# A change to a kernel

A Trainium2 kernel in raw Bass. Each change is traced through the code before it is run; then its result is given, and at the end why.

## The inputs

From the reference program:

~~~python
kernel_name = 'mk_gnn_preln_d4_gnn_r16_3c1c4b'
~~~

The reference program's inputs, by name, type and shape:

~~~text
x: float32 [3125, 128]
src: int32 [100000]
dst: int32 [100000]
edge_type_16: int32 [100000]
edge_weight: float32 [100000]
L0_gnn_W1: float32 [128, 128]
L0_gnn_a_src1: float32 [4, 32]
L0_gnn_a_dst1: float32 [4, 32]
L0_gnn_b1: float32 [128]
L0_gnn_W2: float32 [128, 128]
L0_gnn_a_src2: float32 [4, 32]
L0_gnn_a_dst2: float32 [4, 32]
L0_gnn_b2: float32 [128]
L1_gnn_weights: float32 [4, 128, 128]
L2_gnn_Wself1: float32 [128, 128]
L2_gnn_Wneigh1: float32 [128, 128]
L2_gnn_b1: float32 [128]
L2_gnn_Wself2: float32 [128, 128]
L2_gnn_Wneigh2: float32 [128, 128]
L2_gnn_b2: float32 [128]
L2_gnn_Wself3: float32 [128, 128]
L2_gnn_Wneigh3: float32 [128, 128]
L2_gnn_b3: float32 [128]
L2_gnn_Wskip1: float32 [128, 128]
L2_gnn_Wskip2: float32 [128, 128]
L2_gnn_g1: float32 [128]
L2_gnn_beta1: float32 [128]
L2_gnn_g2: float32 [128]
L2_gnn_beta2: float32 [128]
L2_gnn_g3: float32 [128]
L2_gnn_beta3: float32 [128]
L2_gnn_a1: float32 []
L2_gnn_a2: float32 []
L2_gnn_a3: float32 []
L3_gnn_edge_emb_W: float32 [16, 32]
L3_gnn_msg_W: float32 [128, 160]
L3_gnn_msg_b: float32 [128]
L3_gnn_upd_W: float32 [128, 128]
L3_gnn_upd_b: float32 [128]
L3_gnn_ln_g: float32 [128]
L3_gnn_ln_b: float32 [128]
~~~

## The kernel

This version passes the check below. Parts that the changes do not touch are left out, as marked.

~~~python
from contextlib import ExitStack
import concourse.bass as bass
from concourse import mybir
F32 = mybir.dt.float32
BF16 = mybir.dt.bfloat16
I32 = mybir.dt.int32
ALU = mybir.AluOpType
ACT = mybir.ActivationFunctionType
AX = mybir.AxisListType
N = 3125
D = 128
E = 100000
# ... lines 13 to 15 left out
TP = 128
# ... lines 17 to 19 left out
NP = CH * CW
AQ = 4
AW = NP // AQ
AH = AW // 2
RW = 2 * NP // TP
TL = NP - (NT - 1) * TP
XL = N - (NT - 1) * TP
# ... lines 27 to 33 stand in the diff
HOT = 4 * GM
TW, TN = 112, 28
HB = 12
HALF = [slice(0, HB * TP), slice(HB * TP, NP)]
ABSENT = 1e30
assert TW * TN == NP and NCH % (4 * GM) == 0 and NCH >= EC + NT - 1
assert TS * NT == N and 0 < XL <= TL <= TP and 0 < EL <= EC and EC % (2 * GB) == 0 and EC % (4 * GM) == 0 and NT == 1 + 3 * 7 + 3
def rows_of(t):
    return TL if isinstance(t, int) and t == NT - 1 else TP
# ... lines 43 to 75 left out
def turns(eng, first, last, per, body, order=None, ordered=0, after=None):
    start = order.n if order else 0
    with eng.Fori(first, last) as i:
        if order:
            order.off = (i - first) * ordered
        for u in range(per):
            body(i * per + u, u, False)
        if after:
            after(i - first)
    if order:
        assert order.n == start + ordered
        order.n, order.off = start + ordered * (last - first), 0
def steps(eng, g, body, order=None, ordered=0):
    for i in range(2):
        body(i, i, True)
    turns(eng, 1, EC // g // 2, 2, body, order, 2 * ordered)
def halves(eng, body):
    for t in (0, slice(1, NT - 1), NT - 1):
        if isinstance(t, int):
# ... lines 95 to 99 left out
                    body(i, u)
def group(i, g):
    return slice(g * i, g * i + g) if isinstance(i, int) else bass.ds(i * g, g)
class EdgeSteps:
    def __init__(self, g, areas, dt, upto, ones, loaded, rows, eq_done, summed, targets, copied, added):
# ... lines 105 to 119 stand in the diff
                 out):
    with ExitStack() as ctx:
        def sb(name, shape, dt=F32):
            return ctx.enter_context(nc.sbuf_tensor(name, shape, dt))
        sems = {}
        def S(name):
            if name not in sems:
                sems[name] = ctx.enter_context(nc.semaphore(name))
            return sems[name]
        edge_d = nc.dram_tensor("edge_weight_and_count", [NP * NP + JUNK, 2], F32).ap()
        edge_m = edge_d[0:NP * NP, :].rearrange("(n d) k -> n (d k)", d=NP)
# ... lines 131 to 135 left out
        rec_d = nc.dram_tensor("sorted_edges", [TP * NCH, 2], I32).ap()
        fm = sb("feature_major", [128, 9 * NP])
        def arr(k):
            return fm[:, k * NP:(k + 1) * NP]
        X, Dinv, H, Sf, Df, P0, P1, P2, P3 = (arr(k) for k in range(9))
        seg = fm[0:TP, 5 * NP:9 * NP].rearrange("p (h n) -> p h n", h=HEADS)
        tiles = sb("tiles", [128, 10176])
        A = [tiles[0:TP, s * NP:(s + 1) * NP] for s in range(3)]
        pair = [tiles[:, u * 3200:u * 3200 + 2 * (HALF[u].stop - HALF[u].start)].rearrange("p (n k) -> p n k", k=2)
                for u in range(2)]
        mask = [tiles[:, 6400 + u * 1600:6400 + u * 1600 + HALF[u].stop - HALF[u].start] for u in range(2)]
        NM = sb("node_major", [TP, NT, D])
        edges = sb("edges", [TP, 3, EC], I32)
# ... lines 149 to 151 left out
        def mat(name):
            if name not in mats:
                k = len(mats)
                assert k < 22
                mats[name] = consts[:, k * 128:(k + 1) * 128]
            return mats[name]
        cols = sb("columns", [128, 64])
        col_at = {}
        def col(name):
            if name not in col_at:
                col_at[name] = len(col_at)
                assert len(col_at) <= 64
# ... lines 164 to 171 left out
        ident, mean_m, ones_m, block_m = mat("ident"), mat("mean"), mat("ones"), mat("block")
        zeros = sb("zeros", [TP, 512])[:, :]
        junk_i = sb("junk_i", [TP, GB], I32)
        junk_f = sb("junk_f", [TP, GB])
        U = [tiles[:, s * NP:(s + 1) * NP].rearrange("p (h n) -> p h n", h=HEADS) for s in range(3)]
        hp = [tiles[:, 3 * NP + s * 256:3 * NP + (s + 1) * 256].rearrange("p (g n) -> p g n", g=2) for s in range(3)]
        den = sb("attention_sum", [128, AW])
        def accs(q):
            a = P2[:, 2 * AW:4 * AW] if q < 2 else fm[:, 3 * NP:3 * NP + 2 * AW]
            return a.rearrange("p (g n) -> p g n", g=2)
        rows = fm[0:TP, 3 * NP:7 * NP].rearrange("p (s k h n) -> p s k h n", s=2, k=2, h=HEADS)
        parts = [rows[0:3, s, 1, 0, :].bitcast(BF16).rearrange("p (h n) -> p h n", h=2) for s in range(2)]
        turned_rows = den[0:HEADS * NT, 0:3 * TP].rearrange("p (k n) -> p k n", k=3)
        row_rest = den[0:2 * NT, 3 * TP:4 * TP]
# ... lines 186 to 199 stand in the diff
        ws = sb("value_slot", [TP, 2, GB, 4], BF16)
        vs = sb("sum_slot", [TP, 2, GB, 4])
        pay = sb("weight_and_count", [TP, 2, GB, 2])
        jk = sb("junk_step", [TP, 2, GB])
        idx = sb("target", [TP, 2, GB], I32)
        same = sb("same_key", [TP, 2, GB])
        gs = sb("gather_index", [TP, GS, GM], I32)
        wrec = sb("copies_then_records", [TP, 2 * NCH])
        rec = wrec[:, :].bitcast(I32).rearrange("p (c k) -> p c k", k=2)
# ... lines 209 to 212 left out
        place_slot = sb("place_slot", [TP, 2, GB], I32)
        rec_slot = sb("record_slot", [TP, 2, GB, 2], I32)
        totals, prefix, chunks, starts = (sb(f"bucket_{n}", [TP, NT]) for n in ("totals", "prefix", "chunks", "starts"))
        chunks_i = sb("bucket_chunks_i", [TP, NT], I32)
        tile_at = sb("tile_of_chunk", [1, NCH], I32)
        lane_row = sb("lane_row", [TP, TP])
        bucket, mark, count, place = (fm[0:TP, 8 * NP + k * EC:8 * NP + (k + 1) * EC] for k in range(4))
        lane = edges[:, :, :].rearrange("p k c -> p (k c)")[:, 0:NCH].bitcast(F32)
        TR = fm[0:TW, 3 * NP:3 * NP + TYPES * D].rearrange("p (k n) -> p k n", k=TYPES)
        tab = [a.rearrange("p (t n) -> p t n", t=TN)
               for a in (tiles[0:TW, 0:TN * D], tiles[0:TW, TN * D:2 * TN * D], fm[0:TW, 9 * NP - TN * D:9 * NP])]
        msg_x = fm[0:TW, 5 * NP:5 * NP + TN * D].rearrange("p (t n) -> p t n", t=TN)
        hot = tiles[0:TP, 0:3 * HOT * TP].rearrange("p (s b n) -> p s b n", s=3, b=HOT)
        msg = tiles[0:TP, 2 * TN * D:2 * TN * D + GS * GM * D].rearrange("p (s b n) -> p s b n", s=GS, b=GM)
        assert 2 * TN * D + GS * GM * D <= 3 * NP and GS == 8 and TURNS % 2 and 3 * HOT * TP <= TN * D
# ... lines 228 to 237 left out
        PS = ctx.enter_context(nc.psum_tensor("PS", [128, CH + 1, 512], F32))
        BIG, SM = PS[:, 0:CH, :], PS[:, CH, :]
        big = BIG[:, :, 0:CW]
        bigT = BIG[:, :, :].rearrange("p b (q n) -> p (b q) n", n=128)
        flat = BIG[:, :, :].rearrange("p b n -> p (b n)")
# ... lines 243 to 250 stand in the diff
            return a[:, q * AW:(q + 1) * AW]
        def two(a):
            return a.rearrange("p (u n) -> p u n", u=2)
        def ch(a):
            return a.rearrange("p (b n) -> p b n", b=CH)
# ... lines 256 to 284 left out
        @block.sync
        def _(sp):
            full = (NT - 1) * TP
            sp.dma_start(NM[:, 0:NT - 1, :], x[0:full, :].rearrange("(t p) n -> p t n", p=TP)).then_inc(S("x_loaded"), 16)
            sp.dma_start(NM[0:XL, NT - 1, :], x[full:, :]).then_inc(S("x_loaded"), 16)
            sp.wait_ge(S("zero_tile"), 1)
# ... lines 291 to 299 stand in the diff
                    n = rows_of(t)
                    sp.dma_start(A[s][0:n, :], matrix[cols_of(t), :]).then_inc(S(f"tile_in{s}"), 16)
                sweep(sp, k, body)
            def counts_out(t, u):
                sp.wait_ge(S("count_copied"), t * 2 + (u + 1))
                sp.dma_start(count_m[cols_of(t), HALF[u]], copy_out[u][0:rows_of(t), :]).then_inc(S("count_out"), 16)
# ... lines 306 to 314 left out
            def stream_pairs(layer, out):
                def body(t, u):
                    if not (isinstance(t, int) and t == 0):
# ... lines 318 to 322 left out
                    sp.dma_start(pair[u][0:n], edge_m[cols_of(t), 2 * HALF[u].start:2 * HALF[u].stop].rearrange("p (n k) -> p n k", k=2)
# ... lines 324 to 335 left out
            def load_rows(q):
                cut = slice(q * AW, (q + 1) * AW)
                for part, r in ((rows[:, q % 2, 0, :, :], slice(0, HEADS)), (rows[:, q % 2, 1, 2:HEADS, :], slice(HEADS + 2, 2 * HEADS))):
                    sp.dma_start(part, rows_d[r, cut].unsqueeze(0).to_broadcast([TP, r.stop - r.start, AW])).then_inc(S(f"rows_in{q % 2}"), 16)
# ... lines 340 to 351 left out
            def own_weights(layer):
                sp.wait_ge(S("self_out"), 16 * (layer + 1))
                for h in range(HEADS):
                    sp.dma_start(P3[HC * h:HC * h + HC, :], rows_d[2 * HEADS + h:2 * HEADS + h + 1, 0:NP].to_broadcast([HC, NP])).then_inc(S("self_in"), 16)
            def attention(layer):
# ... lines 357 to 359 left out
                for q in range(AQ):
                    m = AQ * layer + q
                    base = NT * m
                    def body(t, c, k):
                        n = rows_of(t)
                        sp.wait_ge(S("hp_free"), t + (base + 1))
                        features = NM[0:n, t, :] if isinstance(t, int) else NM[:, bass.ds(t, 1), :].rearrange("p o n -> p (o n)")
# ... lines 367 to 370 left out
                        if isinstance(t, int) and t == 1 and q == 0:
                            load_rows(1)
                            own_weights(layer)
                        if isinstance(t, int) and t == 0 and 0 < q < AQ - 1:
# ... lines 375 to 378 left out
                        if isinstance(t, int) and t == 20 and q:
# ... lines 380 to 382 left out
            sp.wait_ge(S("edges_cleared"), 16 * (2 * NT + 1))
            sp.wait_ge(S("records_cleared"), 16)
# ... lines 385 to 404 left out
            for s in range(2):
                sp.wait_ge(S(f"records_sorted{s}"), 8 * EC)
            sp.dma_start(wrec[:, :].bitcast(I32), rec_d.rearrange("(p c) k -> p (c k)", p=TP)).then_inc(S("records_loaded"), 16)
# ... lines 408 to 413 left out
            sp.wait_ge(S("out_written"), 16)
        @block.gpsimd
        def _(pool):
            o = Order(pool, S("pool_order"))
            for k, pad in enumerate((NP - 1, NP - 1, 0)):
# ... lines 419 to 425 stand in the diff
            o(nc.gpsimd.memset(s1[:, :], 0.0))
            o(nc.gpsimd.memset(d1[:, :], 0.0))
            o(nc.gpsimd.memset(smax[:, :, :], 0.0))
            for m in (ident, block_m):
                o(nc.gpsimd.memset(m, 0.0))
# ... lines 431 to 435 left out
            o(nc.gpsimd.memset(upto[:, :], 1.0))
            o(nc.gpsimd.affine_select(out=ident, in_=ident, compare_op=ALU.not_equal, fill=1.0,
                                      base=0, pattern=[[-1, 128]], channel_multiplier=1))
            o(nc.gpsimd.affine_select(out=upto[:, :], in_=upto[:, :], compare_op=ALU.is_ge, fill=0.0, base=0,
                                      pattern=[[1, TP]], channel_multiplier=-1))
            o(nc.gpsimd.tensor_copy(upto_b[:, :], upto[:, :]))
# ... lines 442 to 445 left out
            o(nc.gpsimd.iota(junk_i[:, 0:GB], pattern=[[TP, GB]], base=NP * NP, channel_multiplier=1))
            pool.nop().then_inc(S("consts_made"), 1)
            pool.wait_ge(S("edges_cleared"), 16 * (2 * NT + 1))
            def scatter(i, s, first):
                pool.wait_ge(S("edge_targets"), i + 1)
                if not (first and s == 0):
                    pool.wait_ge(S("counts_added"), i * (16 * GB))
                pool.nop(nofuse=True)
                for a in range(GB):
                    nc.gpsimd.indirect_dma_start(
                        out=edge_d, out_offset=bass.IndirectOffsetOnAxis(ap=idx[:, s, a:a + 1], axis=0),
                        in_=pay[:, s, a, :], in_offset=None, bounds_check=NP * NP + JUNK - 1,
                        compute_op=ALU.add).then_inc(S("counts_added"), 16)
            steps(pool, GB, scatter)
            pool.wait_ge(S("counts_added"), 16 * EC)
            pool.nop().then_inc(S("count_done"), 1)
            pool.wait_ge(S("records_cleared"), 16)
            pool.wait_ge(S("places_made"), 1)
            def sort_edges(i, s, first):
                if not first:
                    pool.wait_ge(S(f"records_sorted{s}"), i * (8 * GB) - 8 * GB * s)
                    pool.nop(nofuse=True)
                o(nc.gpsimd.tensor_copy(place_slot[:, s, :], dstI[:, group(i, GB)]))
                o(nc.gpsimd.tensor_copy(rec_slot[:, s, :, :], edges[:, 0:3:2, group(i, GB)].rearrange("p k c -> p c k")))
                pool.nop(nofuse=True)
                for a in range(GB):
                    nc.gpsimd.indirect_dma_start(
                        out=rec_d, out_offset=bass.IndirectOffsetOnAxis(ap=place_slot[:, s, a:a + 1], axis=0),
                        in_=rec_slot[:, s, a, :], in_offset=None, bounds_check=TP * NCH - 1).then_inc(S(f"records_sorted{s}"), 16)
            steps(pool, GB, sort_edges, o, 2)
            for s in range(3):
                pool.wait_ge(S(f"table_out{s}"), 16 * ((TYPES + 2 - s) // 3))
            def gather(s):
                for a in range(GM):
# ... lines 480 to 482 left out
            for s in range(GS):
                pool.wait_ge(S("gather_index"), s + 1)
                gather(s)
            with pool.Fori(1, TURNS // 2) as i:
                for s in range(GS):
                    pool.wait_ge(S("gather_index"), i * GS + (s + 1))
                    pool.wait_ge(S("messages_summed"), i * GS + (s + 1 - GS))
                    pool.nop(nofuse=True)
                    gather(s)
            for s in range(4):
                pool.wait_ge(S("gather_index"), TURNS // 2 * GS + (s + 1))
                pool.wait_ge(S("messages_summed"), TURNS // 2 * GS + (s + 1 - GS))
                gather(s)
        @block.tensor
        def _(pe):
            pe.nop().then_inc(S("tile_free"), 3)
            pe.nop().then_inc(S("hp_free"), 3)
            def mm(out_ap, lhsT, rhs, start=True, stop=True):
                return nc.tensor.matmul(out_ap, lhsT, rhs, start=start, stop=stop)
            def product(terms, ready, done, by_chunk=None):
                for sem, v in ready:
                    pe.wait_ge(S(sem), v)
                for b in range(CH):
                    if by_chunk:
                        pe.wait_ge(S(by_chunk[0]), by_chunk[1] + b + 1)
                    for j, (w, a) in enumerate(terms):
                        last = mm(big[:, b, :], w, chunk(a, b), j == 0, j == len(terms) - 1)
# ... lines 510 to 515 left out
            def to_node_major(a, ready, strided=False):
                for sem, v in ready:
                    pe.wait_ge(S(sem), v)
                for t in range(NT):
                    n = TS if strided else rows_of(t)
                    nodes = slice(t, N, NT) if strided else slice(t * TP, t * TP + n)
                    last = nc.tensor.transpose(bigT[0:n, t, :], a[:, nodes], ident)
                last.then_inc(S("turned"), 1)
            def to_feature_major(ready):
                for sem, v in ready:
                    pe.wait_ge(S(sem), v)
                for t in range(NT):
# ... lines 528 to 557 stand in the diff
                    pe.wait_ge(S("group_copied"), NG * k + g)
                for t in tiles_of(g):
                    n = rows_of(t)
                    last = nc.tensor.transpose(SM[0:n, (t % 4) * TP:(t % 4 + 1) * TP], SOURCE[k][:, t * TP:t * TP + n], ident)
                last.then_inc(S("group_turned"), 1)
            def aggregate(k):
                turn_group(k, 0)
                for t in range(NT):
# ... lines 566 to 570 left out
                    for b in range(CH):
                        if t == 0:
                            pe.wait_ge(S("part_ready"), CH * k + b + 1)
                        last = mm(big[:, b, :], NM[0:n, t, :], A[s][0:n, b * CW:(b + 1) * CW], t == 0, t == NT - 1)
# ... lines 575 to 579 left out
            def degree(t, u):
                pe.wait_ge(S("count_copied"), t * 2 + (u + 1))
                first, stop = isinstance(t, int) and t == 0, isinstance(t, int) and t == NT - 1
                n = rows_of(t)
                for b in half_banks[u]:
                    w = min(512, NP - b * 512)
                    last = mm(BIG[:, b, 0:w], ones_m[0:n, :], copy_out[u][0:n, b * 512 - HALF[u].start:b * 512 - HALF[u].start + w],
                              first, stop)
                last.then_inc(S("deg_used"), 1)
            def turn_weights(t, u):
                pe.wait_ge(S(f"pair_in{u}"), t * 16 + 16 * (NT + 1))
                if not (isinstance(t, int) and t == 0):
# ... lines 592 to 595 left out
                for d in range(u * HB, NT if u else HB):
                    w = rows_of(d)
                    at = (d - u * HB) * TP
                    last = nc.tensor.transpose(bigT[0:w, d, 0:n], pair[u][0:n, at:at + w, 0], ident[0:n, 0:n])
# ... lines 600 to 602 left out
            for layer in range(2):
                W = mat("W1") if layer == 0 else mat("W2")
                if layer == 0:
                    layer_norm(0)
                    pe.wait_ge(S("bucket_totals"), 1)
                    mm(SM[:, 448:448 + NT], upto[:, :], totals[:, :])
                    mm(SM[:, 480:480 + NT], ones_m, totals[:, :]).then_inc(S("bucket_sums"), 1)
# ... lines 610 to 616 left out
                for t in range(NT):
                    n = rows_of(t)
                    last = mm(SM[0:n, 2 * HEADS * t:2 * HEADS * (t + 1)], H[:, t * TP:t * TP + n], selectors[:, :])
                last.then_inc(S("columns_summed"), 1)
                to_node_major(H, [])
                pe.wait_ge(S("s_cols"), layer + 1)
                if layer == 0:
# ... lines 624 to 630 stand in the diff
                    edge_results_read(build_s)
                    halves(pe, degree)
                    pe.wait_ge(S("deg_read"), 1)
                else:
                    pe.wait_ge(S("nm_ready"), NM_ATT[layer])
# ... lines 636 to 640 left out
                for t in range(NT):
# ... lines 642 to 644 left out
                    for h in range(HEADS):
                        last = nc.tensor.transpose(BIG[0:n, t % CH, h * TP:(h + 1) * TP],
# ... lines 647 to 649 left out
                for k in range(2):
                    last = nc.tensor.transpose(SM[0:HEADS * NT, k * TP:(k + 1) * TP], logit[k][:, :], ident)
# ... lines 652 to 654 left out
                nc.tensor.transpose(SM[0:HEADS * NT, 2 * TP:3 * TP], logit[2][:, :], ident).then_inc(S("self_made"), 1)
# ... lines 656 to 662 left out
                def attend(m, t, c, k, g):
                    first, stop = isinstance(t, int) and t == 0, isinstance(t, int) and t == NT - 1
# ... lines 665 to 667 left out
                    if m and first:
                        pe.wait_ge(S("sums_copied"), 2 * m + g - 1)
                    n = rows_of(t)
                    for u in range(2):
                        for e in range(2):
                            last = mm(acc[g][u][64 * e:64 * e + 64], hp[c % 3][0:n, g, 64 * e:64 * e + 64],
                                      U[c % 3][0:n, 2 * g + e, u * AH:(u + 1) * AH], first, stop)
# ... lines 675 to 677 left out
                for h in range(2):
                    for u in range(2):
                        last = mm(kinks[h][:, u, :], zeros[:, 0:TP], zeros[:, 0:AH])
# ... lines 681 to 685 left out
                for q in range(AQ):
                    m = first_m + q
                    def body(t, c, k):
                        last = isinstance(t, int) and t == NT - 1
# ... lines 690 to 699 left out
            def turn_parameters():
                for k in range(3):
                    mm(SM[:, 400 + k:401 + k], mean_m, col(f"sb{k + 1}"))
                nc.tensor.transpose(SM[:, 0:128], mat("msgx"), ident)
                nc.tensor.transpose(SM[:, 128:256], mat("updW"), ident)
                nc.tensor.transpose(SM[0:32, 256:384], msge[:, :], ident)
                nc.tensor.transpose(SM[0:32, 384:384 + TYPES], emb[:, :], ident[0:TYPES, 0:TYPES]).then_inc(S("w_turned"), 1)
# ... lines 707 to 710 left out
            for b in range(CH):
                pe.wait_ge(S("krylov_last"), b + 1)
                for k in range(3):
                    mm(big[:, b, :], mat(f"LW{k}"), chunk(V[k], b), k == 0, False)
            pe.wait_ge(S("last_scaled"), 1)
            for b in range(CH):
                mm(big[:, b, :], mat("LW3"), chunk(P1, b), False, True).then_inc(S("lanczos_out"), 1)
            def type_products():
                pe.wait_ge(S("group_copied"), NG * 3)
                mm(SM[0:TYPES, 0:D], embT[:, :], weT[:, :], True, False)
                mm(SM[0:TYPES, 0:D], ones_m[0:1, 0:TYPES], msgb_row[:, :], False, True).then_inc(S("types_made"), 1)
            layer_norm(2, type_products)
            pe.wait_ge(S("types_copied"), 1)
            for j in range(3):
                aggregate(3 + j)
                def variance(b):
                    pe.wait_ge(S("sage_square"), CH * j + b + 1)
                    mm(big[:, b, :], mean_m, chunk(P3, b)).then_inc(S("sage_var"), 1)
                for b in range(CH):
                    pe.wait_ge(S("sage_agg"), CH * j + b + 1)
                    mm(big[:, b, :], mat(f"Wself{j + 1}"), chunk(SIN[j], b), True, False)
                    mm(big[:, b, :], mat(f"Wneigh{j + 1}"), chunk(P0, b), False, True).then_inc(S("sage_out"), 1)
# ... lines 733 to 757 left out
            def sum_block(i, k, block):
# ... lines 759 to 762 left out
                for s in range(4):
                    slot = block % 2 * 4 + s
                    pe.wait_ge(S(f"gathered{slot}"), (k + block // 2) * (16 * GM) + 16 * GM)
                    for a in range(GM):
                        last = nc.tensor.matmul(flat[:, bass.ds(at[s * GM + a], TP)], msg[:, slot, a, :], hot[:, block % 3, s * GM + a, :],
# ... lines 768 to 778 left out
        def _(act):
# ... lines 780 to 782 left out
            def copy_nm(others=0, strided=False):
                turned[0] += others + 1
                act.wait_ge(S("turned"), turned[0])
                if strided:
                    o(A_(NM[0:TS, :, :], bigT[0:TS, 0:NT, :], ACT.Copy))
                else:
                    o(A_(NM[:, 0:NT - 1, :], bigT[:, 0:NT - 1, :], ACT.Copy))
                    o(A_(NM[0:TL, NT - 1, :], bigT[0:TL, NT - 1, :], ACT.Copy))
# ... lines 791 to 807 left out
            def copy_group(k, g):
# ... lines 809 to 812 left out
                A_(NM[0:n, tiles_of(g).start:tiles_of(g).stop, :],
                   SM[0:n, 0:TP * len(tiles_of(g))].rearrange("p (t n) -> p t n", n=D), ACT.Copy).then_inc(S("group_copied"), 1)
            act.nop().then_inc(S("exp_e"), 2)
            act.wait_ge(S("pads_made"), 1)
            for part in EDGE_ROWS:
                n = EC if part.stop < TP else EL
                rng = slice(part.start * EC, part.start * EC + (part.stop - part.start) * n)
# ... lines 820 to 829 left out
            for n, a in (("a1", a1), ("a2", a2), ("a3", a3)):
                act.dma_start(col(n), a.rearrange("(o k) -> o k", o=1).to_broadcast([128, 1])).then_inc(S("params"), 16)
# ... lines 832 to 834 left out
            for layer in range(2):
                for b in range(CH):
                    act.wait_ge(S("gat_h"), CH * layer + b + 1)
                    A_(chunk(H, b), big[:, b, :], ACT.Copy).then_inc(S("gat_h_copied"), 1)
                copy_nm()
                if layer == 0:
                    act.wait_ge(S("keys_made"), 1)
                    def load_key(i, s):
                        A_(ks[:, s, :], keyF[:, group(i, GB)], ACT.Copy).then_inc(S("edge_keys"), 1)
                    def load_value(i, s):
                        A_(ws[:, s, :, 0:3], w3[:, group(i, GB), :], ACT.Copy).then_inc(S("edge_values"), 1)
                    for i in range(2):
# ... lines 847 to 859 stand in the diff
                    if not (isinstance(t, int) and t == 0):
                        act.wait_ge(S("seg_step"), t * (2 * HEADS) + (2 * HEADS * NT * layer + HEADS * (u - 1)))
                    n = rows_of(t)
                    A_(mask[u][0:n, :], pair[u][0:n, :, 1], ACT.Relu, bias=col("absent")[0:n, :], scale=-ABSENT).then_inc(S("mask_made"), 1)
                    first = isinstance(t, int) and t == 0 and u == 0
                    if layer == 0:
                        if not first:
                            act.wait_ge(S("count_out"), t * 32 + 16 * u)
                            act.wait_ge(S("deg_used"), t * 2 + u)
                        A_(copy_out[u][0:n, :], pair[u][0:n, :, 1], ACT.Copy).then_inc(S("count_copied"), 1)
                    else:
                        act.wait_ge(S(f"pair_turned{u}"), t + 1)
                        if not first:
                            act.wait_ge(S("weight_out"), t * 48 + 16 * u)
                        if u:
                            A_(turned_tail[:, 0:n], bigT[0:TL, NT - 1, 0:n], ACT.Copy).then_inc(S("tail_copied"), 1)
                        A_(turned_out[:, :, 0:n], bigT[:, u * HB:(u + 1) * HB, 0:n], ACT.Copy).then_inc(S("weight_copied"), 1)
                halves(act, mask_pair)
                if layer == 0:
                    act.wait_ge(S("deg_read"), 1)
                    inverse(Dinv, Dinv, -1.0).then_inc(S("degree_inverse"), 1)
                act.wait_ge(S("seg_step"), SEG_ALL[layer])
                for s in range(3):
                    for g in range(2):
                        for e in range(2):
                            o(A_(hp[s][:, g, 64 * e + HC:64 * e + 2 * HC], ones_m[:, 0:HC], ACT.Copy))
                act.nop().then_inc(S("ones_placed"), 1)
                act.wait_ge(S("rows_made"), layer + 1)
                A_(turned_rows[:, 0:2, :], SM[0:HEADS * NT, 0:2 * TP].rearrange("p (k n) -> p k n", k=2), ACT.Copy).then_inc(S("rows_turned"), 1)
                A_(logit[2][:, :], logit[2][:, :], ACT.Exp).then_inc(S("self_weight"), 1)
                act.wait_ge(S("self_made"), layer + 1)
                A_(turned_rows[:, 2, :], SM[0:HEADS * NT, 2 * TP:3 * TP], ACT.Copy).then_inc(S("self_turned"), 1)
                def by_source(columns, t, h):
                    i = t * HEADS + h
                    return columns[0:rows_of(t), i:i + 1] if isinstance(t, int) else columns[:, bass.ds(i, 1)]
# ... lines 895 to 907 left out
                def copy_sums(q):
# ... lines 909 to 912 left out
                    for g in range(2):
                        A_(two(accs(q)[:, g, :]), PS[:, 2 * g:2 * g + 2, 0:AH], ACT.Copy).then_inc(S("sums_copied"), 1)
# ... lines 915 to 919 left out
                for q in range(AQ):
                    m = first_m + q
                    def body(t, c, k):
                        last = isinstance(t, int) and t == NT - 1
# ... lines 924 to 935 left out
                        if isinstance(t, int) and t == 0 and q:
# ... lines 937 to 967 left out
            def copy_types():
                act.wait_ge(S("types_made"), 1)
                A_(type_part[:, :], SM[0:TYPES, 0:D], ACT.Copy).then_inc(S("types_copied"), 1)
# ... lines 971 to 1006 left out
            o(A_(msg_x, bigT[0:TW, :, :], ACT.Copy))
            act.nop().then_inc(S("nm_ready"), 1)
            act.wait_ge(S("msg_t"), 1)
            A_(TR, bigT[0:TW, 0:TYPES, :], ACT.Copy).then_inc(S("table_types_copied"), 1)
# ... lines 1011 to 1014 left out
            def index_slot(i, s):
                A_(gs[:, s, :], rec[:, group(i, GM), 0], ACT.Copy).then_inc(S("gather_index"), 1)
            for s in range(GS):
                index_slot(s, s)
            with act.Fori(0, TURNS // 2 - 1) as i:
                for s in range(GS):
                    act.wait_ge(S(f"gathered{s}"), i * (16 * GM) + 16 * GM)
                    index_slot(i * GS + (s + GS), s)
            for s in range(4):
                act.wait_ge(S(f"gathered{s}"), (TURNS // 2 - 1) * (16 * GM) + 16 * GM)
                index_slot(TURNS // 2 * GS + s, s)
# ... lines 1026 to 1028 left out
        def _(dve):
# ... lines 1030 to 1034 left out
            def from_turned(op, result, other):
                q = N // 512 * 512
                for r, t, u in ((result[:, 0:q].rearrange("p (b n) -> p b n", n=512), BIG[:, 0:6, 0:512],
                                 other and other[:, 0:q].rearrange("p (b n) -> p b n", n=512)),
                                (result[:, q:N], BIG[:, 6, 0:N - q], other and other[:, q:N])):
# ... lines 1040 to 1068 left out
            dve.nop().then_inc(S("ln_in"), CH)
            layer_norm(0, H)
            def edge_steps(e):
                def equal(i, s, reused):
                    dve.wait_ge(S(e.rows), i + 1)
# ... lines 1074 to 1092 stand in the diff
                    o(v.tensor_copy(pay[:, s, :, 1], vs[:, s, :, 3]))
                    v.tensor_tensor(idx[:, s, 0:e.g], jk[:, s, 0:e.g], keyF[:, at], ALU.add).then_inc(S(e.targets), 1)
                equal(0, 0, False)
                for i in range(2):
                    body(i, i, True)
                return body
            def junk_steps(g, junk, key):
                for a in range(g):
                    cut = slice(a, EC, g)
                    o(v.tensor_scalar(junk[:, cut], key[:, cut], -1.0, junk_f[:, a:a + 1], ALU.mult, ALU.add))
            mark_i = mark.bitcast(I32)
            def count_buckets():
# ... lines 1105 to 1109 left out
                one = ones_m[:, 0:1].to_broadcast([TP, TP])
                o(v.tensor_tensor_scan(lane_row[:, :], one, one, 0.0, ALU.mult, ALU.add))
                dve.wait_ge(S("bucket_sums"), 1)
                o(v.tensor_tensor(prefix[:, :], SM[:, 448:448 + NT], totals[:, :], ALU.subtract))
                o(v.tensor_scalar(chunks_i[:, :], SM[:, 480:480 + NT], float(TP - 1), None, ALU.add))
                o(v.tensor_scalar(chunks_i[:, :], chunks_i[:, :], 7, None, ALU.logical_shift_right))
                o(v.tensor_copy(chunks[:, :], chunks_i[:, :]))
                o(v.tensor_tensor_scan(starts[:, :], ones_m[:, 0:1].to_broadcast([TP, NT]), chunks[:, :], 0.0, ALU.mult, ALU.add))
# ... lines 1118 to 1120 left out
                number, tile = (fm[0:1, 8 * NP + EC + k * NCH:8 * NP + EC + (k + 1) * NCH] for k in range(2))
                one = ones_m[0:1, 0:1].to_broadcast([1, NCH])
# ... lines 1123 to 1129 left out
            def rank_bucket(turn):
                which = bass.ds(turn, 1)
                o(v.tensor_scalar(mark, bucket, lane_row[:, which], None, ALU.is_equal))
                o(v.tensor_tensor_scan(count, ones_m[:, 0:1].to_broadcast([TP, EC]), mark, prefix[:, which], ALU.mult, ALU.add))
                o(v.tensor_tensor(mark, mark, count, ALU.mult))
                o(v.tensor_tensor(place, place, mark, ALU.add))
            def place_edges():
# ... lines 1137 to 1139 left out
                o(v.scalar_tensor_tensor(dstI, dstI, float(NCH), mark_i, ALU.mult, ALU.add))
# ... lines 1141 to 1143 left out
            for a in (keyF, wF):
                o(v.memset(a[:, EC:], 0.0))
            o(v.tensor_copy(keyF[:, 0:EC], dstI))
            o(v.scalar_tensor_tensor(keyF[:, 0:EC], srcI, float(NP), keyF[:, 0:EC], ALU.mult, ALU.add))
            o(v.tensor_copy(junk_f[:, :], junk_i[:, :]))
            junk_steps(GB, junkD, keyF)
# ... lines 1150 to 1158 left out
            for layer in range(2):
# ... lines 1160 to 1163 left out
                sums = SM[:, 0:2 * HEADS * NT].rearrange("p (t k) -> p t k", k=2 * HEADS)
# ... lines 1165 to 1174 left out
                if layer == 0:
# ... lines 1176 to 1179 left out
                    dve.wait_ge(S("edge_keys"), EC // GB + 2)
                    dve.wait_ge(S("edge_values"), EC // GB + 2)
# ... lines 1182 to 1323 left out
            for j in range(3):
                for b in range(CH):
                    bank_summed(dve, 3 + j, b)
                    v.tensor_tensor(chunk(P0, b), big[:, b, :], chunk(Dinv, b), ALU.mult).then_inc(S("sage_agg"), 1)
# ... lines 1328 to 1368 left out
            for i in range(TURNS):
                if i >= 3:
                    dve.wait_ge(S("messages_summed"), 4 * (i - 2))
                v.tensor_tensor(hot[:, i % 3, :, :], lane_row[:, :].unsqueeze(1).to_broadcast([TP, HOT, TP]),
                                lane[:, group(i, HOT)].unsqueeze(2).to_broadcast([TP, HOT, TP]), ALU.is_equal).then_inc(S("lanes_made"), 1)
# ... lines 1374 to 1391 left out
def kernel(**inputs):
# ... lines 1393 to 1398 left out
    for name in _INS:
# ... lines 1400 to 1403 left out
        args.append(nc.dram_tensor(f"in_{name}_dram", a.shape, _mybir.dt.from_np(a.dtype), kind="ExternalInput").ap())
    args.append(nc.dram_tensor("out_0_dram", (N, D), _mybir.dt.float32, kind="ExternalOutput").ap())
# ... lines 1406 to 1408 left out
~~~

## The check

Each version is built for the chip and then run in the instruction-level simulator with its race detector on. The run must end, and the outputs must be finite and agree with the reference within bounds. A version can fail by a data race, a semaphore race, a deadlock, NaN or inf, wrong values, a read of memory that it has not written, or a refusal by the build. The simulator fills memory that was never written with NaN and refuses most reads of bytes that still belong to an earlier tile.

## Change 1, to the kernel above

~~~diff
--- before.py
+++ after.py
@@ -27,7 +27,7 @@
 TS = N // NT
 EC = 784
 EL = E - (TP - 1) * EC
-GB, GM, GS = 8, 2, 8
+GB, GM, GS = 14, 2, 8
 JUNK = GB * TP
 NCH = 808
 TURNS = NCH // (4 * GM)
@@ -105,15 +105,21 @@
         self.g, self.upto, self.ones = g, upto, ones
         self.loaded, self.rows, self.eq_done, self.summed = loaded, rows, eq_done, summed
         self.targets, self.copied, self.added = targets, copied, added
-        n, d = g * g * TP, g * TP
-        size = n + 2 * d
-        self.words = size if dt == F32 else (size + 1) // 2
-        self.eq, self.diagonal, self.eqd = [], [], []
+        half, row, d = g // 2, (g + 1) * TP, g * TP
+        n = half * row
+        self.per = g + 2
+        self.words = (n + 2 * d) // 2
+        self.start = [b * row if b < half else (g - 1 - b) * row + (b + 1) * TP for b in range(g)]
+        self.diagonal_slot = [b if b < half else half + g - 1 - b for b in range(g)]
+        self.flat, self.diagonal, self.eqd = [], [], []
         for a in areas:
-            a = a[:, 0:self.words] if dt == F32 else a[:, 0:self.words].bitcast(dt)
-            self.eq.append(a[:, 0:n].rearrange("p (b n) -> p b n", b=g))
-            self.diagonal.append(a[:, 0:n + d].rearrange("p (b n) -> p b n", b=g)[:, :, 0:TP])
+            a = a[:, 0:self.words].bitcast(dt)
+            self.flat.append(a[:, 0:n])
+            self.diagonal.append([a[:, 0:n].rearrange("p (i n) -> p i n", n=row)[:, :, 0:TP],
+                                  a[:, d:d + half * d].rearrange("p (i n) -> p i n", n=d)[:, :, 0:TP]])
             self.eqd.append(a[:, n + d:n + 2 * d].rearrange("p (b n) -> p b n", b=g))
+    def columns(self, s, b, first, last):
+        return self.flat[s][:, self.start[b] + (first - b) * TP:self.start[b] + (last - b) * TP]
 def graph_layers(nc, x, src, dst, etype, eweight, W1, as1, ad1, b1, W2, as2, ad2, b2, LW,
                  Wself1, Wneigh1, sb1, Wself2, Wneigh2, sb2, Wself3, Wneigh3, sb3, Wskip1, Wskip2,
                  g1, beta1, g2, beta2, g3, beta3, a1, a2, a3, embW, msgW, msgb, updW, updb, lng, lnb,
@@ -186,14 +192,15 @@
         row_parts = den[0:2 * NT, 4 * TP:4 * TP + 3 * TP // 2].bitcast(BF16).rearrange("p (k n) -> p k n", k=3)
         def by_head(a):
             return a.rearrange("p (h t) -> p h t", h=HEADS)
-        e0, ecp = 5 * NP, EC + 2 * GB
+        ecp = EC + 2 * GB
+        e0 = 8 * NP - 3 * ecp - 3 * ecp // 2
         keyF, junkD, wF = (fm[0:TP, e0 + k * ecp:e0 + (k + 1) * ecp] for k in range(3))
         e1 = e0 + 3 * ecp
         w3 = fm[0:TP, e1:e1 + 3 * ecp // 2].bitcast(BF16).rearrange("p (c k) -> p c k", k=3)
         upto = sb("upto", [TP, TP])
         upto_b = sb("upto_b", [TP, TP], BF16)
         ones_b = sb("ones_b", [TP, TP], BF16)
-        build_s = EdgeSteps(GB, [fm[0:TP, e1 + 3 * ecp // 2:8 * NP], tiles[0:TP, NP:3 * NP]], BF16, upto_b,
+        build_s = EdgeSteps(GB, [fm[0:TP, 3 * NP:e0], tiles[0:TP, :]], BF16, upto_b,
                             ones_b[:, 0:1], "edge_keys", "edge_rows", "edge_eq", "edge_summed", "edge_targets",
                             "edge_sums", "counts_added")
         ks = sb("key_slot", [TP, 2, GB])
@@ -243,8 +250,10 @@
         half_banks = [range(0, 3), range(3, 7)]
         def cols_of(t):
             return bass.ds(t * TP, TP) if not isinstance(t, int) else slice(t * TP, t * TP + rows_of(t))
-        turned_keys = [bigT[0:TP, 8 * s:8 * s + 8, 0:TP] for s in range(2)]
-        counted = [BIG[0:TP, 6, 0:GB], SM[0:TP, 0:GB]]
+        turned_keys = [PS[0:TP, 4 * s:4 * s + 4, :].rearrange("p b (q n) -> p (b q) n", n=TP)[:, 0:GB, :] for s in range(2)]
+        counted = [PS[0:TP, 4 * s + 3, 256:256 + GB] for s in range(2)]
+        summed = [PS[0:TP, 4 * s + 3, 320:320 + 4 * GB] for s in range(2)]
+        assert GB * TP <= 3 * 512 + 256
         acc = [[PS[:, 2 * g + u, 0:AH] for u in range(2)] for g in range(2)]
         kinks = [PS[:, 4 + 2 * h:6 + 2 * h, 0:AH] for h in range(2)]
         def wide(a, q):
@@ -291,9 +300,9 @@
             for t in range(NT):
                 for k in range(2):
                     n = rows_of(t)
-                    sp.dma_start(edge_m[t * TP:t * TP + n, k * NP:(k + 1) * NP], A[0][0:n, :]).then_inc(S("edges_cleared"), 16)
-            sp.dma_start(edge_d[NP * NP:, :].rearrange("(p o) n -> p (o n)", p=TP), A[0][:, 0:2 * GB]).then_inc(S("edges_cleared"), 16)
-            sp.dma_start(rec_d.rearrange("(p c) k -> p (c k)", p=TP), A[0][:, 0:2 * NCH].bitcast(I32)).then_inc(S("records_cleared"), 16)
+                    sp.dma_start(edge_m[t * TP:t * TP + n, k * NP:(k + 1) * NP], Dinv[0:n, :]).then_inc(S("edges_cleared"), 16)
+            sp.dma_start(edge_d[NP * NP:, :].rearrange("(p o) n -> p (o n)", p=TP), Dinv[:, 0:2 * GB]).then_inc(S("edges_cleared"), 16)
+            sp.dma_start(rec_d.rearrange("(p c) k -> p (c k)", p=TP), Dinv[:, 0:2 * NCH].bitcast(I32)).then_inc(S("records_cleared"), 16)
             def stream(matrix, k):
                 def body(t, s, turn):
                     sp.wait_ge(S("tile_free"), t + (NT * k + 1))
@@ -419,7 +428,7 @@
                 o(nc.gpsimd.memset(edges[96:TP, k, EL:], pad))
             o(nc.gpsimd.memset(wF[96:TP, EL:EC], 0.0))
             pool.nop().then_inc(S("pads_made"), 1)
-            o(nc.gpsimd.memset(A[0], 0.0))
+            o(nc.gpsimd.memset(Dinv, 0.0))
             pool.nop().then_inc(S("zero_tile"), 1)
             o(nc.gpsimd.memset(ones_m, 1.0))
             o(nc.gpsimd.memset(mean_m, 1.0 / D))
@@ -528,30 +537,32 @@
                     n = TP if t < NT - 1 else XL
                     last = nc.tensor.transpose(BIG[:, t // 4, (t % 4) * TP:(t % 4) * TP + n], NM[0:n, t, :], ident[0:n, 0:n])
                 last.then_inc(S("fm_turned"), 1)
-            def key_rows(i, s, e):
+            def key_rows(i, s, e, before=None):
                 pe.wait_ge(S(e.loaded), i + 1)
                 for a in range(e.g):
+                    if a == 12 and not (isinstance(i, int) and i < 2):
+                        pe.wait_ge(S(e.targets), i - 1 if isinstance(i, int) else before * 1)
                     last = nc.tensor.transpose(turned_keys[s][:, a, :],
                                                ks[:, s, a:a + 1].to_broadcast([TP, TP]), ident[0:TP, 0:TP])
                 last.then_inc(S(e.rows), 1)
             def count_equal(i, s, first, e):
-                pe.wait_ge(S(e.eq_done), i * (e.g + 1) + (e.g + 1))
+                pe.wait_ge(S(e.eq_done), i * e.per + e.per)
                 if not first:
                     pe.wait_ge(S(e.copied), i - 1)
                     pe.wait_ge(S(e.targets), i - 1)
                 for a in range(e.g):
-                    mm(counted[s][:, a:a + 1], e.eqd[s][:, a, :], e.ones)
+                    mm(counted[s][:, a:a + 1], e.eqd[s][:, e.diagonal_slot[a], :], e.ones)
             def sum_values(s, e, value, width):
                 for a in range(e.g):
                     for b in range(a + 1):
-                        last = mm(BIG[0:TP, 4 + s, a * width:(a + 1) * width], e.eq[s][:, b, a * TP:(a + 1) * TP],
+                        last = mm(summed[s][:, a * width:(a + 1) * width], e.columns(s, b, a, a + 1),
                                   value(b), b == 0, b == a)
                 last.then_inc(S(e.summed), 1)
             def edge_results_read(e):
                 n = EC // e.g
                 pe.wait_ge(S(e.targets), n)
                 pe.wait_ge(S(e.copied), n)
-                pe.wait_ge(S(e.eq_done), (e.g + 1) * (n + 1))
+                pe.wait_ge(S(e.eq_done), e.per * (n + 1))
             def turn_group(k, g):
                 pe.wait_ge(S("part_ready"), CH * k + (min(4 * TP * (g + 1), NP) - 1) // CW + 1)
                 if k or g:
@@ -624,7 +635,7 @@
                     pe.wait_ge(S("nm_ready"), NM_ATT[0])
                     key_rows(0, 0, build_s)
                     def build(i, s, first):
-                        key_rows(i + 1, 1 - s, build_s)
+                        key_rows(i + 1, 1 - s, build_s, i)
                         count_equal(i, s, first, build_s)
                         sum_values(s, build_s, lambda b: ws[:, s, b, :], 4)
                     steps(pe, GB, build)
@@ -847,13 +858,13 @@
                         load_key(i, i)
                         load_value(i, i)
                     def build(i, s, first):
-                        act.wait_ge(S("edge_eq"), i * (GB + 1) + GB)
+                        act.wait_ge(S("edge_eq"), i * build_s.per + GB)
                         load_key(i + 2, s)
                         act.wait_ge(S("edge_summed"), i + 1)
                         load_value(i + 2, s)
                         if not first:
                             act.wait_ge(S("edge_targets"), i - 1)
-                        A_(vs[:, s, :, :], BIG[0:TP, 4 + s, 0:4 * GB].rearrange("p (a c) -> p a c", c=4), ACT.Copy).then_inc(S("edge_sums"), 1)
+                        A_(vs[:, s, :, :], summed[s].rearrange("p (a c) -> p a c", c=4), ACT.Copy).then_inc(S("edge_sums"), 1)
                     steps(act, GB, build)
                 def mask_pair(t, u):
                     act.wait_ge(S(f"pair_in{u}"), t * 16 + 16 * (NT * layer + 1))
@@ -1074,19 +1085,21 @@
                     if reused:
                         dve.wait_ge(S(e.summed), i - 1)
                     for b in range(e.g):
-                        v.tensor_scalar(e.eq[s][:, b, b * TP:].rearrange("p (a n) -> p a n", n=TP),
+                        v.tensor_scalar(e.columns(s, b, b, e.g).rearrange("p (a n) -> p a n", n=TP),
                                         turned_keys[s][:, b:e.g, :], ks[:, s, b:b + 1], None,
                                         ALU.is_equal, ALU.add, accum_out=same[:, s, b:b + 1]).then_inc(S(e.eq_done), 1)
-                    dve.wait_ge(S(e.eq_done), i * (e.g + 1) + e.g)
-                    v.tensor_tensor(e.eqd[s], e.diagonal[s], e.upto[:, :].unsqueeze(1).to_broadcast([TP, e.g, TP]),
-                                    ALU.mult).then_inc(S(e.eq_done), 1)
+                    dve.wait_ge(S(e.eq_done), i * e.per + e.g)
+                    half = e.g // 2
+                    for k in range(2):
+                        v.tensor_tensor(e.eqd[s][:, k * half:(k + 1) * half, :], e.diagonal[s][k],
+                                        e.upto[:, :].unsqueeze(1).to_broadcast([TP, half, TP]), ALU.mult).then_inc(S(e.eq_done), 1)
                 def body(i, s, first):
                     equal(i + 1, 1 - s, not (first and s == 0))
                     dve.wait_ge(S(e.summed), i + 1)
                     at = group(i, e.g)
+                    dve.wait_ge(S(e.copied), i + 1)
                     o(v.tensor_tensor(jk[:, s, 0:e.g], same[:, s, 0:e.g], counted[s][:, 0:e.g], ALU.subtract))
                     o(v.scalar_tensor_tensor(jk[:, s, 0:e.g], jk[:, s, 0:e.g], 1.0, junkD[:, at], ALU.min, ALU.mult))
-                    dve.wait_ge(S(e.copied), i + 1)
                     if not first:
                         dve.wait_ge(S(e.added), i * (16 * e.g) - 16 * e.g)
                     o(v.tensor_reduce(pay[:, s, :, 0], vs[:, s, :, 0:3], AX.X, ALU.add))
~~~

### Trace

1. Hunks in order.
 - `GB` 8 -> 14. This resizes `JUNK`, the slot tensors and every `EC // GB` count.
 - `EdgeSteps`: the equality blocks are packed two per row, with a new `per`, `start`, `diagonal_slot` and `columns`.
 - `e0` moves so that `w3` ends at the end of P2. Area 0 becomes `fm[3*NP:e0]` and area 1 becomes `tiles` from word 0.
 - PSUM: `turned_keys`, `counted` and `summed` of slot s all lie in banks 4s..4s+3.
 - The zero source changes from `A[0]` to `Dinv` (SP and Pool).
 - PE: a wait on `targets` before transpose 12, `per` in the counts, `diagonal_slot`, `columns`, `summed`.
 - ACT: wait count and copy source.
 - DVE: two diagonal products, and the `copied` wait moved ahead of the `counted` read.

2. Constants. NP = 112*28 = 3136, NT = 25, CH = 7, CW = 448. 784 % 28 = 0, so the assert on `EC % (2 * GB)` holds. The step count is 56: two peeled steps plus 27 trips of two. Slot parity stays i % 2, and EL = 100000 - 127*784 = 432 is unchanged.

3. Does the packing overlap? half = 7, row = 1920, d = 1792, n = 13440. Block b < 7 starts at 1920b with length (14-b)*128. Block b >= 7, with i = 13-b, starts at 1920i + (14-i)*128 and has length (i+1)*128, ending at 1920(i+1).
 - Row 0: b=0 fills 0..1792 and b=13 fills 1792..1920.
 - Row 6: b=6 fills 11520..12544 and b=7 fills 12544..13440.
 The rows are filled exactly with no overlap.

4. Diagonals. The first view takes 1920i, which is the start of block i. The second takes 1792 + 1792i, and 1920i + (14-i)*128 = 1792i + 1792, so it is block 13-i. Its view spans to 14336, past n, but only the first 128 of each block is read. The last read is 12544..12672, which is written. `diagonal_slot[13-i] = 7+i` matches `eqd[:, k*half+i]`. `eqd` lies at 15232..17024 and words = 8512, so 17024 bf16 elements. Both product operands are bf16 in SBUF from partition 0, which is legal.

5. Do the areas fit? ecp = 812, so three arrays take 2436 words and w3 takes 1218. e0 = 25088 - 3654 = 21434 and w3 ends at exactly 8*NP. Area 0 runs 9408..17920, below e0. Area 1 is 0..8512 of 10176. `load_key(57)` reads columns 798..812, inside ecp, and the memset `a[:, EC:]` covers them.

6. PSUM. 14*128 = 1792 = 3*512 + 256, so transposes 12 and 13 fall into bank 4s+3 at 0..256. `counted` is 256..270 and `summed` is 320..376. One bank now holds three uses, so each pair of engines has to be ordered.

7. Could PE write `counted[s]` while DVE still reads keys in bank 4s+3? `count_equal` waits `i * e.per + e.per`: 16, 32, ..., 896. DVE posts 14 + 2 per step, so all key reads of step i are over. That pair is ordered.

8. Could transposes 12 and 13 of step i+1 meet ACT or DVE still reading step i-1 in the same bank? `key_rows(1, ...)` skips the wait, and slot 1 has no earlier step. `key_rows(2)`, called in build(1), waits targets >= 1, so step 0 is finished. Inside the loop, i+1 is an expression, so the wait is `before*1` = i, meaning steps 0..i-1 are finished. The targets increment comes after the jk operations (ordered by `o`) and after `e.copied`, so both the ACT copy and the DVE read are over. Transposes 0..11 touch banks 4(1-s)..+2, whose DVE readers ended at the previous `count_equal` wait.

9. ACT against DVE in bank 4s+3: ACT copies after `edge_summed >= i+1`. DVE reads `counted[s]` only after `e.copied >= i+1`. Meanwhile `equal(i+1)` reads the other four banks. The moved wait closes this. A next visit by `equal(i+2)` needs rows i+3, which come behind targets i+1.

10. Accumulation bits. Each `summed` column group runs b = 0..a without another start between. A later start clears bits of finished groups only, not their data, as the Trainium skill's PSUM page says of `first_mm`. `key_rows` precedes both matmul sets in PE order and never splits a group.

11. Does the new PE wait close a cycle? Trip i: targets i needs DVE body(i-1), which needs rows i+1 and eq for step i, then summed i and copied i. Rows i+1 came from `key_rows(i)` in PE build(i-1), summed i from the same build, and copied i from ACT build(i-1), which waits only for targets i-2. `edge_keys >= i+2` comes from ACT build(i-1) after eq (i-1)*16+14. Pool's scatter i-1 needs targets i and the previous additions. No arc returns to the waiting transpose.

12. Tail. `equal(56)` posts up to 57*16 = 912, and `edge_results_read` waits 16*57. targets and copied are waited at 56. The degree matmuls then reuse banks 0..6 safely. On entry, `key_rows(1)` now reaches bank 7. PE has already waited `s_cols` and `nm_ready`; the `s_cols` increment itself is in left-out lines.

13. Reuse of eq storage: `summed >= i-1` before `equal(i)` covers matmuls of step i-2, and the `eqd` reads precede them on PE. ACT's `load_key(i+2)` waits i*16+14, so all 14 DVE readers of `ks[:, s]` are done.

14. Zero source. Pool memsets all of `Dinv` under `o` before `zero_tile`, and SP waits for that. Area 1 may now cover `A[0]`, which is no longer a DMA source. Is `Dinv` overwritten while the clears read it? The degree comes from pairs that SP loads after its waits on `edges_cleared` and `records_cleared`. The junk DMA moves 28 columns for 14 rows of two, which matches JUNK/TP.

15. Who else owns fm 9408..17920 and 21434..25088? PE reads of the layer-0 product end before `key_rows`, and attention later uses arrays 3..7 as scratch, so nothing shown persists there. The layer-norm scratch, and any early use of P2 or `Dinv`, are in left-out lines; `layer_norm(0, H)` names H. pair[0] at tiles 0..3072 now overlaps area 1; the counts it loads follow `count_done`, behind summed 56.

16. Pool counts. `i*112 - 112*s` matches 16*14 per own-slot step. The total 8*EC = 28*224 = 6272 holds. Junk indices stay below 2^24 (9834496 + 1792), so fp32 arithmetic is exact.

17. Space. The slot tensors grow by under 1 KiB. The total cannot be formed because many tensors are left out.

18. Weighing. Nothing printed fails. The riskiest access is transposes 12 and 13 into the bank that holds the previous sums, closed by `pe.wait_ge(S(e.targets), ... before * 1)`. Residual doubt lies in unseen uses of P2 and `Dinv` during the first layer norm. The forecast is a pass.

Verdict before the run: it passes the check (chance of passing: 80 in 100).

### Result

The version passed the check. It also gave the right result on a Trainium2 chip.

## Why change 1 passed

A near version failed with a data race:

~~~text
PsumBankConflict: PSUM bank conflict (core 0): Activation READ(PS) and the earlier PE WRITE(PS) both use PSUM bank 3, partitions 0-31, and nothing orders them: the earlier instruction is PE instruction #259 and engine Activation is only synchronized with PE instructions through #245.
Prior Instruction I-3168 :  PE Matmult out=[dt.float32@PS_set+1664:[[4096, 128], [1, 128]]] in=[dt.float32@consts_set:[[2816, 128], [1, 128]], dt.float32@key_slot_set+13:[[28, 128], [0, 128]]] start_tensor_calc=True stop_tensor_calc=True is_transpose=True tile_size=(128, 128) tile_position=(0, 0)  update:S[edge_rows]++1
[cut]
~~~

From that version to this one:

~~~diff
--- before.py
+++ after.py
@@ -538,7 +538,9 @@
                     last = nc.tensor.transpose(BIG[:, t // 4, (t % 4) * TP:(t % 4) * TP + n], NM[0:n, t, :], ident[0:n, 0:n])
                 last.then_inc(S("fm_turned"), 1)
-            def key_rows(i, s, e):
+            def key_rows(i, s, e, before=None):
                 pe.wait_ge(S(e.loaded), i + 1)
                 for a in range(e.g):
+                    if a == 12 and not (isinstance(i, int) and i < 2):
+                        pe.wait_ge(S(e.targets), i - 1 if isinstance(i, int) else before * 1)
                     last = nc.tensor.transpose(turned_keys[s][:, a, :],
                                                ks[:, s, a:a + 1].to_broadcast([TP, TP]), ident[0:TP, 0:TP])
@@ -634,5 +636,5 @@
                     key_rows(0, 0, build_s)
                     def build(i, s, first):
-                        key_rows(i + 1, 1 - s, build_s)
+                        key_rows(i + 1, 1 - s, build_s, i)
                         count_equal(i, s, first, build_s)
                         sum_values(s, build_s, lambda b: ws[:, s, b, :], 4)
@@ -1096,7 +1098,7 @@
                     dve.wait_ge(S(e.summed), i + 1)
                     at = group(i, e.g)
+                    dve.wait_ge(S(e.copied), i + 1)
                     o(v.tensor_tensor(jk[:, s, 0:e.g], same[:, s, 0:e.g], counted[s][:, 0:e.g], ALU.subtract))
                     o(v.scalar_tensor_tensor(jk[:, s, 0:e.g], jk[:, s, 0:e.g], 1.0, junkD[:, at], ALU.min, ALU.mult))
-                    dve.wait_ge(S(e.copied), i + 1)
                     if not first:
                         dve.wait_ge(S(e.added), i * (16 * e.g) - 16 * e.g)
~~~

The rule comes from the code's layout and the message. Bank 4s+3 now holds `turned_keys` blocks 12 and 13, `counted[s]` and `summed[s]`, so PE, Activation and DVE must be ordered there. The Trainium skill's PSUM page also makes it a hazard on the chip.

The line that holds it is `pe.wait_ge(S(e.targets), i - 1 if isinstance(i, int) else before * 1)`, placed before transpose 12. For `key_rows(2, ...)` it waits for 1 and in the loop for i, so step i-1 has been copied and subtracted before its bank is rewritten.

The near version lacked that wait. Its message names a PE write at PS+1664, which is 3*512 + 128, from `key_slot` column 13: transpose 13 of slot 0. Activation was synchronized through #245, and #259 is 14 instructions later, exactly one `key_rows`. Likely the reader is the copy of `summed[0]` for step 0, after `edge_summed`, and the writer is `key_rows(2, ...)`.

The moved `dve.wait_ge(S(e.copied), i + 1)` keeps DVE's `counted` read behind Activation's copy in the same bank. No message shows that pair, and no run of the move alone is shown.

The trace in hindsight. The forecast was right. Step 8 decided it: the wait before transpose 12 orders blocks 12 and 13 behind step i-1. Step 9 closed the Activation and DVE pair.

Step 11, "waits only for targets i-2", is false: Activation's build(i-1) also waits `edge_eq` for (i-1)*16+14 and `edge_summed` for i. Neither needs the blocked transpose, so no cycle arises.

Step 12's entry order, step 14's order of the clears against later `Dinv` writes, and step 15's `count_done` order and array ownership rested on left-out lines, as did step 17's unformed total. The pass settles these for the simulator, and the right chip result agrees without proving the absence of a race.

To carry over. When matmul outputs are repacked so that one PSUM bank holds several regions used by different engines, check every engine pair on that bank, including the next reuse of the slot by early transposes, and find the wait that orders each.
